# A change to a kernel

A Trainium2 kernel in Tile. Each change is traced through the code before it is run; then its result is given, and at the end why.

## The inputs

From the reference program:

~~~python
kernel_name = 'mk_macaron_d1_jaxref_r8_7cb82f'
~~~

The reference program's inputs, by name, type and shape:

~~~text
L0_attn_x: float32 [1, 2048, 128]
L0_attn_norm1_g: float32 [128]
L0_attn_norm1_b: float32 [128]
L0_attn_qkv_w: float32 [384, 128]
L0_attn_proj_w: float32 [128, 128]
L0_attn_proj_b: float32 [128]
L0_attn_norm2_g: float32 [128]
L0_attn_norm2_b: float32 [128]
L0_attn_fc1_w: float32 [512, 128]
L0_attn_fc1_b: float32 [512]
L0_attn_fc2_w: float32 [128, 512]
L0_attn_fc2_b: float32 [128]
L0_ffn_Wqkv: float32 [6, 128, 3072]
L0_ffn_q_scale: float32 [6, 64]
L0_ffn_k_scale: float32 [6, 64]
L0_ffn_Wo: float32 [6, 1024, 128]
L0_ffn_ln_g: float32 [6, 128]
L0_ffn_ln_b: float32 [6, 128]
L0_ffn_W1: float32 [6, 128, 682]
L0_ffn_b1: float32 [6, 682]
L0_ffn_W2: float32 [6, 341, 128]
L0_ffn_b2: float32 [6, 128]
~~~

## The kernel

This version passes the check below. Parts that the changes do not touch are left out, as marked.

~~~python
from contextlib import ExitStack
import concourse.bass as bass
import concourse.tile as tile
from concourse import mybir
from concourse._compat import with_exitstack
F32 = mybir.dt.float32
BF16 = mybir.dt.bfloat16
AF = mybir.ActivationFunctionType
ALU = mybir.AluOpType
AX = mybir.AxisListType
PSUM = bass.MemoryType.PSUM
P = 128
N = 2048
DEPTH = 6
HEADS = 16
DH = 64
INNER = HEADS * DH
WIN = 32
CH = 512
NCH = N // CH
AC = 256
NAC = N // AC
SQ = 64
SK = SQ + WIN
STEPS = 4
DI = 341
# ... lines 27 to 30 left out
def kernel_body(ctx: ExitStack, tc: tile.TileContext, a: dict, out: bass.AP):
    nc = tc.nc
    const = ctx.enter_context(tc.tile_pool(name="const", bufs=1))
# ... lines 34 to 36 left out
    rot = const.tile([P, 2, 3, AC], F32, name="rot")
    nc.sync.dma_start(rot.rearrange("p s r t -> p (s r t)"), a["rot"])
    qks = const.tile([P, DEPTH, 2, 2], F32, name="qks")
    nc.sync.dma_start(qks.rearrange("p l s h -> p (l s h)"), a["qks"])
    band = const.tile([P, 2, SK], BF16, name="band")
# ... lines 42 to 46 left out
    ident, hmask, sel_r, rot_m = (sq_consts[:, i, :] for i in range(4))
    sel = const.tile([P, 5, 32], F32, name="sel")
    nc.sync.dma_start(sel, a["sel"])
    lvec = const.tile([P, DEPTH, 9], F32, name="lvec")
# ... lines 51 to 57 left out
    xa = const.tile([P, N + 1], F32, name="xa")
    xf = const.tile([P, N + 1], F32, name="xf")
    for t in (xa, xf):
# ... lines 61 to 64 left out
    def halves(t0, n):
        return ((slice(0, 64), slice(t0, t0 + n)), (slice(64, P), slice(t0 + 1, t0 + n + 1)))
    def mean_var(pool, ps, src, xc, nm):
        mean_ps = ps(f"mean_{nm}")
        nc.tensor.matmul(mean_ps, mean_w, src, start=True, stop=True)
        nc.vector.tensor_tensor(xc, src, mean_ps, ALU.subtract)
        sq = pool.tile([P, CH], F32, tag="lnsq", name=f"lnsq_{nm}", bufs=1)
        nc.scalar.activation(sq, xc, AF.Square)
        return sq
    def variances(sq, var):
        for j in range(4):
            nc.tensor.matmul(
                var[:, j : j + 1], sq[:, j * P : (j + 1) * P], mean_w[:, 0:1],
                start=True, stop=True,
            )
    def broadcast(ps, rstd, nm):
        rb = ps(f"rb_{nm}")
        for j in range(4):
            nc.tensor.matmul(
                rb[:, j * P : (j + 1) * P],
                rstd[:, j : j + 1].to_broadcast([P, P]),
                ident,
                start=True,
                stop=True,
            )
        return rb
    def layernorm(pool, ps, src, name, put):
        xc = pool.tile([P, N], F32, tag="xc", name=f"xc_{name}", bufs=1)
        var_ps = ps(f"var_{name}")
        for c in range(NCH):
            sq = mean_var(pool, ps, src(c), xc[:, c * CH : (c + 1) * CH], f"{name}_{c}")
            variances(sq, var_ps[:, 4 * c : 4 * c + 4])
        rstd = pool.tile([P, 4 * NCH], F32, tag="rstd", name=f"rstd_{name}", bufs=2)
        nc.scalar.activation(rstd, var_ps[:, 0 : 4 * NCH], AF.Sqrt, bias=eps_ln)
        nc.vector.reciprocal(rstd, rstd)
        for c in range(NCH):
            rb = broadcast(ps, rstd[:, 4 * c : 4 * c + 4], f"{name}_{c}")
            put(c, xc[:, c * CH : (c + 1) * CH], rb)
    def ffn_module(m, last):
        with ExitStack() as st:
            wp = st.enter_context(tc.tile_pool(name=f"w{m}", bufs=1))
            def load_qk(l, g):
                w = wp.tile([P, 4, P], F32, tag=f"wqk{g}", name=f"wqk{g}_{m}_{l}")
                nc.sync.dma_start(w, a["Wqk"][l].rearrange("p (g f) -> p g f", g=4)[:, g, :]
                                  .rearrange("p (u f) -> p u f", u=4))
                return w
            def load_v(l, j):
                w = wp.tile([P, CH], F32, tag=f"wv{j}", name=f"wv{j}_{m}_{l}")
                nc.sync.dma_start(w, a["Wv"][l, :, j * CH : (j + 1) * CH])
                return w
            def load_o(l):
                w = wp.tile([P, 8, P], F32, tag="wo", name=f"wo_{m}_{l}")
                nc.sync.dma_start(w, a["Wo"][l].rearrange("(c p) f -> p c f", p=P))
                return w
            def load_ffn(l):
                w1 = wp.tile([P, 2, DI], F32, tag="w1", name=f"w1_{m}_{l}")
                w2 = wp.tile([P, 3, P], F32, tag="w2", name=f"w2_{m}_{l}")
                nc.sync.dma_start(w1, a["W1"][l].rearrange("p (s f) -> p s f", s=2))
                nc.sync.dma_start(
                    w2[:, 0:2, :], a["W2"][l, 0 : 2 * P, :].rearrange("(c p) f -> p c f", p=P)
                )
                nc.sync.dma_start(w2[0:LASTI, 2, :], a["W2"][l, 2 * P : DI, :])
                return w1, w2
            wqk = [load_qk(0, g) for g in range(4)]
            wv = [load_v(0, j) for j in range(2)]
            wo = load_o(0)
            wf = load_ffn(0)
            with ExitStack() as ln:
                lp = ln.enter_context(tc.tile_pool(name=f"ln{m}", bufs=2))
                lps = ln.enter_context(tc.tile_pool(name=f"lps{m}", bufs=4, space=PSUM))
                def put(c, xc, rb):
                    for rows, cols in halves(c * CH, CH):
                        nc.vector.tensor_tensor(xa[rows, cols], xc[rows], rb[rows], ALU.mult)
                layernorm(
                    lp,
                    lambda nm: lps.tile([P, CH], F32, tag="s", name=nm),
                    lambda c: xo[:, c * CH : (c + 1) * CH],
                    f"o{m}",
                    put,
                )
            work = st.enter_context(tc.tile_pool(name=f"work{m}", bufs=2))
            ps_sim = st.enter_context(tc.tile_pool(name=f"ps_sim{m}", bufs=3, space=PSUM))
            ps_small = st.enter_context(tc.tile_pool(name=f"ps_small{m}", bufs=4, space=PSUM))
            ps_ss = st.enter_context(tc.tile_pool(name=f"ps_ss{m}", bufs=1, space=PSUM))
# ... lines 149 to 199 stand in the diff
                if g == 0:
                    d["ss"] = ps_ss.tile([P, CH], F32, tag="ss", name=f"ss_{d['nm']}")
                for u in range(4):
# ... lines 203 to 209 stand in the diff
                d = chunk(l, c)
                t, j = divmod(i, 2)
                ti = 2 * c + t
                nm = f"{d['nm']}_{i}"
                if j == 0:
                    d["v", t] = work.tile([P, INNER], F32, tag="v", name=f"v_{nm}", bufs=2)
                v = d["v", t]
                ps = small(f"pv_{nm}")
                nc.tensor.matmul(ps, xa[:, ti * P : (ti + 1) * P], wv[j], start=True, stop=True)
# ... lines 219 to 252 stand in the diff
                        nt[:, 32 * t : 32 * t + 32], ss[:, t * P : (t + 1) * P], sel[:, 4, :],
                        start=True, stop=True,
                    )
                n = work.tile([P, 2, 2, HEADS], F32, tag="n", name=f"n_{nm}", bufs=1)
# ... lines 257 to 262 stand in the diff
                d["rq"] = rq
                rk = rnk[c % 2]
                nc.vector.reciprocal(
# ... lines 266 to 272 stand in the diff
                for t in range(2):
# ... lines 274 to 292 stand in the diff
                if c == 0:
                    nc.gpsimd.memset(first, 0.0)
                    return
                ps = small(f"pk_{d['nm']}")
                ps3 = ps[:, 0 : 8 * WIN].rearrange("p (h t) -> p h t", h=8)
                nc.tensor.matmul(
# ... lines 299 to 305 stand in the diff
                mask = band[:, 0 if 2 * c + t == 0 else 1, :].unsqueeze(1).to_broadcast([P, 4, SK])
                sims = [ps_sim.tile([P, CH], F32, tag="sim", name=f"sim_{nm}_{p}") for p in range(2)]
                sims = [s[:, 0 : 4 * SK].rearrange("p (i k) -> p i k", k=SK) for s in sims]
                for par in range(2):
                    nc.tensor.matmul(
                        sims[par], ident_b, mask, start=True, stop=False, skip_group_check=True
                    )
                for i in range(4):
                    for s in range(2):
                        for par in range(2):
                            rows = slice(64 * par, 64 * par + 64)
                            at = t * P + SQ * s
                            nc.tensor.matmul(
                                sims[par][SQ * s : SQ * s + SQ, i, :],
                                d["hq"][rows, 4 * h8 + i, at : at + SQ],
# ... lines 321 to 328 stand in the diff
                        st8[:, 0, par, :], sims[par], AX.X, ALU.max, negate=True
                    )
# ... lines 331 to 351 stand in the diff
                if par == 0:
                    d["eT", step] = work.tile([SK, 8, P], F32, tag="eT", name=f"eT_{nm}")
                te = small(f"te_{nm}_{par}")
                te3 = te.rearrange("p (i q) -> p i q", q=P)
                for i in range(4):
                    nc.tensor.transpose(te3[0:SK, i, :], d["e", step][:, par, i, :], ident)
                nc.vector.tensor_copy(d["eT", step][:, 4 * par : 4 * par + 4, :], te3[0:SK])
            def values(l, c, step):
                d = chunk(l, c)
                t, h8 = divmod(step, 2)
                nm = f"{d['nm']}_{step}"
                if h8 == 0:
                    d["oT", t] = work.tile([P, 8, P], F32, tag="oT", name=f"oT_{nm}", bufs=3)
                av = small(f"av_{nm}")
                av3 = av.rearrange("p (i q) -> p i q", q=P)
                for i in range(4):
                    for s in range(2):
                        for par in range(2):
                            h = 8 * h8 + 2 * i + par
                            nc.tensor.matmul(
                                av3[64 * par : 64 * par + 64, i, SQ * s : SQ * s + SQ],
                                d["vs", t][s][:, h * DH : (h + 1) * DH],
                                d["eT", step][:, 4 * par + i, SQ * s : SQ * s + SQ],
# ... lines 375 to 395 stand in the diff
                nm = f"{m}_{l}_{f}"
                t0 = f * CH
                xc = work.tile([P, CH], F32, tag="xc", name=f"xc_{nm}", bufs=1)
                sq = mean_var(work, small, xf[:, t0 : t0 + CH], xc, nm)
# ... lines 400 to 405 stand in the diff
                yield
                rb = broadcast(small, rstd, nm)
                nc.vector.tensor_tensor(xc, xc, rb, ALU.mult)
                nc.gpsimd.tensor_scalar(
                    xc, xc, lvec[:, l, 0:1], lvec[:, l, 1:2], ALU.mult, ALU.add
                )
                yield
                h = work.tile([P, 3, CH], F32, tag="h", name=f"h_{nm}", bufs=1)
                for j in range(3):
                    r = P if j < 2 else LASTI
                    ps = [small(f"pf_{nm}_{j}_{s}") for s in range(2)]
                    for s in (1, 0):
                        nc.tensor.matmul(
                            ps[s][:r], w1[:, s, j * P : j * P + r], xc, start=True, stop=True
                        )
                    gate = work.tile([P, CH], F32, tag="gate", name=f"gate_{nm}_{j}", bufs=1)
                    nc.scalar.activation(
                        gate[:r], ps[1][:r], AF.Gelu, bias=lvec[:r, l, 6 + j : 7 + j]
                    )
                    nc.vector.scalar_tensor_tensor(
# ... lines 426 to 432 stand in the diff
                    nc.tensor.matmul(
                        y, w2[:r, j, :], h[:r, j, :], start=(j == 0), stop=(j == 2)
                    )
                for rows, cols in halves(t0, CH):
                    nc.vector.scalar_tensor_tensor(
                        xa[rows, cols], y[rows], lvec[rows, l, 2:3], xf[rows, cols],
                        ALU.add, ALU.add,
                    )
                if l + 1 == DEPTH:
                    at = slice(t0, t0 + CH)
                    for rows, cols in halves(t0, CH):
                        nc.vector.scalar_tensor_tensor(
                            xo[rows, at], xa[rows, cols], 0.5, xo[rows, at], ALU.mult, ALU.add
                        )
                    if last:
                        nc.sync.dma_start(out[:, at], xo[:, at])
# ... lines 449 to 493 stand in the diff
            work = st.enter_context(tc.tile_pool(name="workl", bufs=2))
            ps_small = st.enter_context(tc.tile_pool(name="ps_l", bufs=7, space=PSUM))
            ps_kv = st.enter_context(tc.tile_pool(name="ps_kv", bufs=1, space=PSUM))
            x = xa
            def small(name):
                return ps_small.tile([P, CH], F32, tag="small", name=name)
            wqkv = wp.tile([P, 3 * P], F32, name="wl_qkv")
            nc.sync.dma_start(wqkv, a["qkv_wT"])
            wproj = wp.tile([P, P], F32, name="wl_proj")
            nc.sync.dma_start(wproj, a["proj_wT"])
            wf1 = wp.tile([P, HID], F32, name="wl_fc1")
            nc.sync.dma_start(wf1, a["fc1_wT"])
            wf2 = wp.tile([P, HID // P, P], F32, name="wl_fc2")
            nc.sync.dma_start(wf2, a["fc2_wT"].rearrange("(c p) f -> p c f", p=P))
            qT = wp.tile([P, N], F32, name="wl_qT")
            def elu1(dst, src, n, nm):
                lo = work.tile([P, CH], F32, tag="lo", name=f"lo_{nm}")
                lo = lo[:, 0:n]
                nc.vector.tensor_scalar(lo, src, 0.0, None, ALU.min)
                nc.scalar.activation(lo, lo, AF.Exp)
                nc.vector.scalar_tensor_tensor(dst, src, 0.0, lo, ALU.max, ALU.add)
            def put0(c, xc, rb):
                nc.vector.tensor_tensor(x[:, c * CH : (c + 1) * CH], xc, rb, ALU.mult)
            layernorm(work, small, lambda c: xo[:, c * CH : (c + 1) * CH], "ol", put0)
            kv_ps = ps_kv.tile([P, CH], F32, tag="kv", name="kv_ps")
            def put1(c, xc, rb):
                hn = work.tile([P, CH], F32, tag="hn", name=f"hn1_{c}")
                nc.vector.tensor_tensor(hn, xc, rb, ALU.mult)
                nc.gpsimd.tensor_scalar(hn, hn, avec[:, 0:1], avec[:, 1:2], ALU.mult, ALU.add)
                ps = small(f"plq_{c}")
                nc.tensor.matmul(ps, wqkv[:, 0:P], hn, start=True, stop=True)
                elu1(qT[:, c * CH : (c + 1) * CH], ps, CH, f"q{c}")
                for j in range(4):
                    ps = small(f"plkv_{c}_{j}")
                    nc.tensor.matmul(
                        ps[:, 0 : 2 * P], hn[:, j * P : (j + 1) * P], wqkv[:, P : 3 * P],
                        start=True, stop=True,
                    )
                    k = work.tile([P, P], F32, tag="lk", name=f"lk_{c}_{j}")
                    elu1(k, ps[:, 0:P], P, f"k{c}_{j}")
                    v = work.tile([P, P + 1], F32, tag="lv", name=f"lv_{c}_{j}")
                    nc.gpsimd.memset(v[:, P : P + 1], 1.0)
                    nc.scalar.copy(v[:, 0:P], ps[:, P : 2 * P])
                    first, final = c == 0 and j == 0, c == NCH - 1 and j == 3
                    nc.tensor.matmul(kv_ps[:, 0 : P + 1], k, v, start=first, stop=final)
            layernorm(work, small, lambda c: x[:, c * CH : (c + 1) * CH], "l1", put1)
            kv = wp.tile([P, P], F32, name="wl_kv")
            nc.vector.tensor_tensor(kv, kv_ps[:, 0:P], hmask, ALU.mult)
            ksum = wp.tile([P, 1], F32, name="wl_ksum")
            nc.vector.tensor_copy(ksum, kv_ps[:, P : P + 1])
            km = wp.tile([P, P], F32, name="wl_km")
            nc.vector.tensor_scalar(km, hmask, ksum, None, ALU.mult)
            for c in range(NCH):
                cols = slice(c * CH, (c + 1) * CH)
                num, den = small(f"pln_{c}"), small(f"pld_{c}")
                nc.tensor.matmul(num, kv, qT[:, cols], start=True, stop=True)
                nc.tensor.matmul(den, km, qT[:, cols], start=True, stop=True)
                z = work.tile([P, CH], F32, tag="z", name=f"z_{c}")
                nc.vector.tensor_scalar(z, den, 1e-6, None, ALU.add)
                nc.vector.reciprocal(z, z)
                nc.vector.tensor_tensor(z, num, z, ALU.mult)
                y = small(f"ply_{c}")
                nc.tensor.matmul(y, wproj, z, start=True, stop=True)
                nc.vector.scalar_tensor_tensor(
                    x[:, cols], y, avec[:, 2:3], x[:, cols], ALU.add, ALU.add
                )
            def put2(c, xc, rb):
                cols = slice(c * CH, (c + 1) * CH)
                hn = work.tile([P, CH], F32, tag="hn", name=f"hn2_{c}")
                nc.vector.tensor_tensor(hn, xc, rb, ALU.mult)
                nc.gpsimd.tensor_scalar(hn, hn, avec[:, 3:4], avec[:, 4:5], ALU.mult, ALU.add)
                h = work.tile([P, HID // P, CH], F32, tag="lh", name=f"lh_{c}")
                for j in range(HID // P):
                    ps = small(f"pl1_{c}_{j}")
                    nc.tensor.matmul(ps, wf1[:, j * P : (j + 1) * P], hn, start=True, stop=True)
                    nc.scalar.activation(h[:, j, :], ps, AF.Gelu, bias=avec[:, 6 + j : 7 + j])
                y = small(f"pl2_{c}")
                for j in range(HID // P):
                    nc.tensor.matmul(
                        y, wf2[:, j, :], h[:, j, :], start=(j == 0), stop=(j == HID // P - 1)
                    )
                res = work.tile([P, CH], F32, tag="res", name=f"res_{c}")
                nc.vector.scalar_tensor_tensor(
                    res, y, avec[:, 5:6], x[:, cols], ALU.add, ALU.add
                )
                nc.gpsimd.tensor_tensor(xo[:, cols], xo[:, cols], res, ALU.add)
            layernorm(work, small, lambda c: x[:, c * CH : (c + 1) * CH], "l2", put2)
    def no_earlier():
        nc.gpsimd.memset(xa[64:P, 0:1], 0.0)
# ... lines 583 to 586 left out
def _shape_constants():
# ... lines 588 to 592 left out
    t = np.arange(AC, dtype=np.float64)[None, :]
    ang = inv[:, None] * t
    scale = base[:, None] ** ((t - AC // 2) / (WIN // 2))
    cos, sin = np.cos(ang), np.sin(ang)
    rot = np.stack(
        [
            np.stack([8.0 * cos * scale, 8.0 * sin * scale, -8.0 * sin * scale], 1),
            np.stack([cos / scale, sin / scale, -sin / scale], 1),
# ... lines 601 to 603 left out
    rot = np.tile(rot.reshape(32, -1), (4, 1)).astype(np.float32)
    back = base ** (AC / (WIN // 2))
    c, s = np.diag(back * np.cos(AC * inv)), np.diag(back * np.sin(AC * inv))
    one = np.block([[c, -s], [s, c]])
    rot_m = np.kron(np.eye(2), one)
    i, j = np.arange(SQ)[:, None], np.arange(SK)[None, :]
    near = (j >= i) & (j <= i + WIN)
    usual = np.concatenate([near, near], 0)
    first = np.concatenate([near & (j >= WIN), near], 0)
    band = np.where(np.stack([first, usual], 1), 0.0, -(2.0**100)).astype(ml_dtypes.bfloat16)
    r = np.arange(P)
    sel_r = (r[:, None] % 32 == r[None, :] // 32).astype(np.float64)
    squares = np.stack(
        [r[:, None] == r[None, :], r[:, None] // 8 == r[None, :] // 8, sel_r, rot_m], 1
# ... lines 618 to 624 left out
    return {
        "rot": rot,
# ... lines 627 to 631 left out
def _laid_out(i):
# ... lines 633 to 637 left out
    qk = w[:, :, : 2 * INNER].reshape(DEPTH, P, 2, 4, 4, 2, 32)
    a["Wqk"] = qk.transpose(0, 1, 3, 2, 5, 4, 6).reshape(DEPTH, P, 2 * INNER)
    a["Wv"] = w[:, :, 2 * INNER :]
    a["Wo"] = g["L0_ffn_Wo"]
    a["W1"], a["W2"] = g["L0_ffn_W1"], g["L0_ffn_W2"]
    qks = np.stack([g["L0_ffn_q_scale"], g["L0_ffn_k_scale"]], 1).reshape(DEPTH, 2, 2, 32)
    a["qks"] = np.tile(qks.transpose(3, 0, 1, 2).reshape(32, -1), (4, 1))
    b1 = np.zeros((DEPTH, 6, P), np.float32)
    for s in range(2):
        for j in range(3):
            r = P if j < 2 else LASTI
            at = s * DI + j * P
            b1[:, 3 * s + j, :r] = g["L0_ffn_b1"][:, at : at + r]
# ... lines 651 to 674 left out
~~~

## The check

Each version is built for the chip and then run in the instruction-level simulator with its race detector on. The run must end, and the outputs must be finite and agree with the reference within bounds. A version can fail by a data race, a semaphore race, a deadlock, NaN or inf, wrong values, a read of memory that it has not written, or a refusal by the build. The simulator fills memory that was never written with NaN and refuses most reads of bytes that still belong to an earlier tile. Tile gives a tile its slot at its first write; tiles of one tag take their slots in the order in which the code first writes them, while other ready work may be reordered; a deadlock over slots is found when the kernel is built.

## Change 1, to the kernel above

~~~diff
--- before.py
+++ after.py
@@ -149,51 +149,47 @@
             def small(name):
                 return ps_small.tile([P, CH], F32, tag="small", name=name)
             tabs = {}
-            def tables(l):
-                t = work.tile([P, 2, 4, AC], F32, tag="tab", name=f"tab_{m}_{l}")
-                for s in range(2):
-                    for i, (r, half) in enumerate(((0, 0), (1, 0), (2, 1), (0, 1))):
-                        nc.gpsimd.tensor_scalar(
-                            t[:, s, i, :], rot[:, s, r, :], qks[:, l, s, half : half + 1],
-                            None, ALU.mult,
-                        )
-                tabs[l] = t
+            def tables(l, s):
+                t = work.tile([P, 4, AC], F32, tag="tab", name=f"tab{s}_{m}_{l}", bufs=3)
+                for i, (r, half) in enumerate(((0, 0), (1, 0), (2, 1), (0, 1))):
+                    nc.gpsimd.tensor_scalar(
+                        t[:, i, :], rot[:, s, r, :], qks[:, l, s, half : half + 1], None, ALU.mult
+                    )
+                tabs[l, s] = t
             chunks = {}
             def chunk(l, c):
                 if (l, c) not in chunks:
                     chunks[l, c] = {"nm": f"{m}_{l}_{c}"}
                 return chunks[l, c]
-            def project(l, c, g):
+            def project(l, c, g, s):
                 d = chunk(l, c)
                 nm = f"{d['nm']}_{g}"
-                if g == 0:
-                    for s in "qk":
-                        d[s] = work.tile([P, 2, 4, AC], F32, tag=f"ab{s}", name=f"ab{s}_{nm}", bufs=1)
-                    d["sq"] = {}
+                if g == 0 and s == 0:
+                    d["q"] = work.tile([P, 2, 4, AC], F32, tag="abq", name=f"abq_{nm}", bufs=1)
+                if g % 2 == 0 and s == 1:
+                    d["k", g // 2] = work.tile(
+                        [P, 2, 2, AC], F32, tag="abk", name=f"abk_{nm}", bufs=3
+                    )
                 xs = xa[:, c * AC : (c + 1) * AC]
-                sqs = []
-                for s in range(2):
-                    ps = small(f"p{s}_{nm}")
-                    ps3 = ps.rearrange("p (u t) -> p u t", u=2)
-                    for u in range(2):
-                        nc.tensor.matmul(
-                            ps3[:, u, :], wqk[g][:, 2 * s + u, :], xs, start=True, stop=True
-                        )
-                    prod = work.tile([P, 2, 2, AC], F32, tag="prod", name=f"prod{s}_{nm}", bufs=2)
-                    nc.vector.tensor_tensor(
-                        prod,
-                        ps3.unsqueeze(2).to_broadcast([P, 2, 2, AC]),
-                        tabs[l][:, s].rearrange("p (u v) t -> p u v t", u=2),
-                        ALU.mult,
-                    )
-                    sq = work.tile([P, 2, AC], F32, tag="sq", name=f"sq{s}_{nm}", bufs=4)
-                    nc.scalar.activation(sq, ps3, AF.Square)
-                    sqs.append(sq)
-                    nc.gpsimd.tensor_tensor(
-                        d["qk"[s]][:, :, g, :], prod[:, 0], prod[:, 1], ALU.add
-                    )
-                d["sq"][g] = sqs
-                if c == NAC - 1 and l + 1 < DEPTH:
+                ps = small(f"p{s}_{nm}")
+                ps3 = ps.rearrange("p (u t) -> p u t", u=2)
+                for u in range(2):
+                    nc.tensor.matmul(
+                        ps3[:, u, :], wqk[g][:, 2 * s + u, :], xs, start=True, stop=True
+                    )
+                prod = work.tile([P, 2, 2, AC], F32, tag="prod", name=f"prod{s}_{nm}", bufs=2)
+                nc.vector.tensor_tensor(
+                    prod,
+                    ps3.unsqueeze(2).to_broadcast([P, 2, 2, AC]),
+                    tabs[l, s].rearrange("p (u v) t -> p u v t", u=2),
+                    ALU.mult,
+                )
+                sq = work.tile([P, 2, AC], F32, tag="sq", name=f"sq{s}_{nm}", bufs=4)
+                nc.scalar.activation(sq, ps3, AF.Square)
+                d["sq", g, s] = sq
+                to = d["q"][:, :, g, :] if s == 0 else d["k", g // 2][:, :, g % 2, :]
+                nc.gpsimd.tensor_tensor(to, prod[:, 0], prod[:, 1], ALU.add)
+                if c == NAC - 1 and s == 1 and l + 1 < DEPTH:
                     wqk[g] = load_qk(l + 1, g)
             def square_sums(l, c, g):
                 d = chunk(l, c)
@@ -203,7 +199,7 @@
                     nc.tensor.matmul(
                         d["ss"][32 * u : 32 * u + 32, 0:AC],
                         sel[:, g, :],
-                        d["sq"][g][u // 2][:, u % 2, :],
+                        d["sq", g, u // 2][:, u % 2, :],
                         start=(g == 0), stop=(g == 3),
                     )
             def values_proj(l, c, i):
@@ -219,34 +215,52 @@
                 nc.scalar.copy(v[:, j * CH : (j + 1) * CH], ps)
                 if c == NAC - 1 and t == 1 and l + 1 < DEPTH:
                     wv[j] = load_v(l + 1, j)
-                if j == 1:
-                    ve = work.tile([SK, INNER], F32, tag="ve", name=f"ve_{nm}", bufs=2)
-                    vo = work.tile([SK, INNER], F32, tag="vo", name=f"vo_{nm}", bufs=2)
-                    if ti == 0:
-                        nc.gpsimd.memset(ve[0:WIN, :], 0.0)
-                    else:
-                        vp = d["v", 0] if t else chunks[l, c - 1]["v", 1]
-                        nc.sync.dma_start(ve[0:WIN, :], vp[96:P, :])
-                    nc.sync.dma_start(ve[WIN:SK, :], v[0:64, :])
-                    nc.sync.dma_start(vo, v[WIN:P, :])
-                    d["vs", t] = (ve, vo)
-            def gather(l, c, s):
-                d = chunk(l, c)
-                off = 0 if s == "q" else WIN
-                h = work.tile([P, 8, off + AC], F32, tag=f"h{s}", name=f"h{s}_{d['nm']}")
-                d["h" + s] = h
+            def values_windows(l, c, t):
+                d = chunk(l, c)
+                ti = 2 * c + t
+                nm = f"{d['nm']}_{t}"
+                v = d["v", t]
+                ve = work.tile([SK, INNER], F32, tag="ve", name=f"ve_{nm}", bufs=2)
+                vo = work.tile([SK, INNER], F32, tag="vo", name=f"vo_{nm}", bufs=2)
+                if ti == 0:
+                    nc.gpsimd.memset(ve[0:WIN, :], 0.0)
+                else:
+                    vp = d["v", 0] if t else chunks[l, c - 1]["v", 1]
+                    nc.sync.dma_start(ve[0:WIN, :], vp[96:P, :])
+                nc.sync.dma_start(ve[WIN:SK, :], v[0:64, :])
+                nc.sync.dma_start(vo, v[WIN:P, :])
+                d["vs", t] = (ve, vo)
+            def gather_q(l, c):
+                d = chunk(l, c)
+                h = work.tile([P, 8, AC], F32, tag="hq", name=f"hq_{d['nm']}")
+                d["hq"] = h
                 for j in range(4):
                     for u in range(2):
                         r = 64 * (j % 2) + 32 * u
                         nc.sync.dma_start(
-                            h[r : r + 32, j // 2 :: 2, off:],
-                            d[s][32 * j : 32 * j + 32, u],
+                            h[r : r + 32, j // 2 :: 2, :], d["q"][32 * j : 32 * j + 32, u]
                         )
-            def norms(l, c):
+            def gather_k(l, c, g2):
+                d = chunk(l, c)
+                if g2 == 0:
+                    d["hk"] = work.tile([P, 8, WIN + AC], F32, tag="hk", name=f"hk_{d['nm']}")
+                for j in range(4):
+                    for u in range(2):
+                        r = 64 * (j % 2) + 32 * u
+                        first = 4 * g2 + j // 2
+                        nc.sync.dma_start(
+                            d["hk"][r : r + 32, first : first + 3 : 2, WIN:],
+                            d["k", g2][32 * j : 32 * j + 32, u],
+                        )
+            def norms_a(l, c):
                 d = chunk(l, c)
                 nm = d["nm"]
                 ss = work.tile([P, AC], F32, tag="ss", name=f"sss_{nm}", bufs=1)
                 nc.vector.tensor_copy(ss, d["ss"][:, 0:AC])
+                d["sss"] = ss
+            def norms_b(l, c):
+                d = chunk(l, c)
+                nm, ss = d["nm"], d["sss"]
                 nt = small(f"nt_{nm}")
                 for t in range(2):
                     nc.tensor.matmul(
@@ -257,6 +271,10 @@
                 nc.vector.tensor_scalar(
                     n.rearrange("p t s h -> p (t s h)"), nt[:, 0:64], 1e-24, None, ALU.max
                 )
+                d["n"] = n
+            def norms_c(l, c):
+                d = chunk(l, c)
+                nm, n = d["nm"], d["n"]
                 nc.scalar.activation(n, n, AF.Sqrt)
                 rq = work.tile([P, 2, HEADS], F32, tag="rq", name=f"rq_{nm}", bufs=2)
                 nc.vector.reciprocal(rq, n[:, :, 0, :])
@@ -266,7 +284,7 @@
                     rk.rearrange("p t (g r) -> p t g r", g=4)[:, :, :, 0:4],
                     n[:, :, 1, :].rearrange("p t (g j) -> p t g j", g=4),
                 )
-            def scale_keys(l, c):
+            def spread_norms(l, c):
                 d = chunk(l, c)
                 nm = d["nm"]
                 rt = small(f"rt_{nm}")
@@ -274,19 +292,22 @@
                     nc.tensor.transpose(rt[:, t * P : (t + 1) * P], rnk[c % 2][:, t, :], ident)
                 rts = work.tile([P, AC], F32, tag="rts", name=f"rts_{nm}", bufs=1)
                 nc.vector.tensor_copy(rts, rt[:, 0:AC])
-                for g2 in range(2):
-                    rs = [small(f"r_{nm}_{2 * g2 + i}") for i in range(2)]
-                    for i in range(2):
-                        rows = slice(32 * (2 * g2 + i), 32 * (2 * g2 + i) + 32)
-                        nc.tensor.matmul(
-                            rs[i][:, 0:AC], sel_r[rows, :], rts[rows, :], start=True, stop=True
-                        )
-                    for i in range(2):
-                        k = d["k"][:, :, 2 * g2 + i, :]
-                        nc.vector.tensor_tensor(
-                            k, k, rs[i][:, 0:AC].unsqueeze(1).to_broadcast([P, 2, AC]), ALU.mult
-                        )
-                gather(l, c, "k")
+                d["rts"] = rts
+            def scale_keys(l, c, g2):
+                d = chunk(l, c)
+                nm, rts = d["nm"], d["rts"]
+                rs = [small(f"r_{nm}_{2 * g2 + i}") for i in range(2)]
+                for i in range(2):
+                    rows = slice(32 * (2 * g2 + i), 32 * (2 * g2 + i) + 32)
+                    nc.tensor.matmul(
+                        rs[i][:, 0:AC], sel_r[rows, :], rts[rows, :], start=True, stop=True
+                    )
+                for i in range(2):
+                    k = d["k", g2][:, :, i, :]
+                    nc.vector.tensor_tensor(
+                        k, k, rs[i][:, 0:AC].unsqueeze(1).to_broadcast([P, 2, AC]), ALU.mult
+                    )
+                gather_k(l, c, g2)
             def earlier_keys(l, c):
                 d = chunk(l, c)
                 first = d["hk"][:, :, 0:WIN]
@@ -299,7 +320,7 @@
                     ps3, rot_m, chunks[l, c - 1]["hk"][:, :, AC:], start=True, stop=True
                 )
                 nc.scalar.copy(first, ps3)
-            def probabilities(l, c, step):
+            def similarities(l, c, step):
                 d = chunk(l, c)
                 t, h8 = divmod(step, 2)
                 nm = f"{d['nm']}_{step}"
@@ -321,8 +342,9 @@
                                 d["hk"][rows, 4 * h8 + i, at : at + SK],
                                 start=False, stop=True, skip_group_check=True,
                             )
-                e = work.tile([P, 2, 4, SK], F32, tag="e", name=f"e_{nm}", bufs=3)
+                d["sims", step] = sims
                 st8 = work.tile([P, 2, 2, 4], F32, tag="st8", name=f"st8_{nm}", bufs=3)
+                d["st8", step] = st8
                 rq = d["rq"][:, t, 8 * h8 : 8 * h8 + 8].rearrange("p (i r) -> p r i", r=2)
                 for par in range(2):
                     nc.vector.tensor_reduce(
@@ -331,21 +353,32 @@
                     nc.vector.tensor_tensor(
                         st8[:, 0, par, :], st8[:, 0, par, :], rq[:, par, :], ALU.mult
                     )
-                    for i in range(4):
-                        nc.scalar.activation(
-                            e[:, par, i, :], sims[par][:, i, :], AF.Exp,
-                            bias=st8[:, 0, par, i : i + 1],
-                            scale=rq[:, par, i : i + 1],
-                            accum_out=st8[:, 1, par, i : i + 1],
-                        )
+            def exponentials(l, c, step, par):
+                d = chunk(l, c)
+                t, h8 = divmod(step, 2)
+                if par == 0:
+                    d["e", step] = work.tile(
+                        [P, 2, 4, SK], F32, tag="e", name=f"e_{d['nm']}_{step}", bufs=3
+                    )
+                e, st8 = d["e", step], d["st8", step]
+                rq = d["rq"][:, t, 8 * h8 : 8 * h8 + 8].rearrange("p (i r) -> p r i", r=2)
+                for i in range(4):
+                    nc.scalar.activation(
+                        e[:, par, i, :], d["sims", step][par][:, i, :], AF.Exp,
+                        bias=st8[:, 0, par, i : i + 1],
+                        scale=rq[:, par, i : i + 1],
+                        accum_out=st8[:, 1, par, i : i + 1],
+                    )
+            def normalised(l, c, step):
+                d = chunk(l, c)
+                st8 = d["st8", step]
                 nc.vector.reciprocal(st8[:, 1], st8[:, 1])
-                ef = e.rearrange("p r i k -> p (r i) k")
+                ef = d["e", step].rearrange("p r i k -> p (r i) k")
                 nc.gpsimd.tensor_tensor(
                     ef, ef,
                     st8[:, 1].rearrange("p r i -> p (r i)").unsqueeze(2).to_broadcast([P, 8, SK]),
                     ALU.mult,
                 )
-                d["e", step] = e
             def transposed(l, c, step, par):
                 d = chunk(l, c)
                 nm = f"{d['nm']}_{step}"
@@ -375,21 +408,18 @@
                                 start=True, stop=True,
                             )
                 nc.scalar.copy(d["oT", t][:, 4 * h8 : 4 * h8 + 4, :], av3)
-            def output(l, c):
+            def output(l, c, t):
                 nonlocal wo
                 d = chunk(l, c)
-                y = small(f"y_{d['nm']}")
-                for t in range(2):
-                    for i in range(8):
-                        nc.tensor.matmul(
-                            y[:, t * P : (t + 1) * P], wo[:, i, :], d["oT", t][:, i, :],
-                            start=(i == 0), stop=(i == 7),
-                        )
-                for rows, cols in halves(c * AC, AC):
-                    nc.vector.tensor_tensor(xf[rows, cols], y[rows, 0:AC], xa[rows, cols], ALU.add)
-                if c == NAC - 1 and l + 1 < DEPTH:
+                y = small(f"y_{d['nm']}_{t}")
+                for i in range(8):
+                    nc.tensor.matmul(
+                        y[:, 0:P], wo[:, i, :], d["oT", t][:, i, :], start=(i == 0), stop=(i == 7)
+                    )
+                for rows, cols in halves(c * AC + t * P, P):
+                    nc.vector.tensor_tensor(xf[rows, cols], y[rows, 0:P], xa[rows, cols], ALU.add)
+                if t == 1 and c == NAC - 1 and l + 1 < DEPTH:
                     wo = load_o(l + 1)
-                chunks.pop((l, c - 2), None)
             def feed_forward(l, f):
                 nonlocal wf
                 w1, w2 = wf
@@ -400,6 +430,7 @@
                 yield
                 var = small(f"var_{nm}")
                 variances(sq, var)
+                yield
                 rstd = work.tile([P, 4], F32, tag="rstd", name=f"rstd_{nm}", bufs=2)
                 nc.scalar.activation(rstd, var[:, 0:4], AF.Sqrt, bias=eps_ln)
                 nc.vector.reciprocal(rstd, rstd)
@@ -426,7 +457,7 @@
                         h[:r, j, :], ps[0][:r], lvec[:r, l, 3 + j : 4 + j], gate[:r],
                         ALU.add, ALU.mult,
                     )
-                yield
+                    yield
                 y = small(f"yf_{nm}")
                 for j in range(3):
                     r = P if j < 2 else LASTI
@@ -449,45 +480,54 @@
                 elif f == NCH - 1:
                     wf = load_ffn(l + 1)
             plan = {}
-            def at(step, fn, *args):
-                plan.setdefault(step, []).append((fn, args))
+            def at(step, pos, fn, *args):
+                plan.setdefault(step, []).append((pos, len(plan[step]) if step in plan else 0, fn, args))
             def more(gen):
                 next(gen, None)
             per = STEPS * NAC
             for l in range(DEPTH):
                 for c in range(NAC):
                     t0 = per * l + STEPS * c
+                    if c == 0:
+                        at(t0 - 9, 46, tables, l, 0)
+                        at(t0 - 7, 46, tables, l, 1)
+                    for g in range(4):
+                        for s in range(2):
+                            at(t0 - 6 + g, 20 + 10 * s, project, l, c, g, s)
+                        at(t0 - 3 + g, 50, values_proj, l, c, g)
+                        at(t0 - 6 + g, 70, square_sums, l, c, g)
+                    for t in range(2):
+                        at(t0 - 2 + 2 * t, 62, values_windows, l, c, t)
+                    at(t0 - 2, 1, gather_q, l, c)
+                    at(t0 - 2, 2, norms_a, l, c)
+                    at(t0 - 2, 15, norms_b, l, c)
+                    at(t0 - 2, 65, norms_c, l, c)
+                    at(t0 - 1, 5, spread_norms, l, c)
+                    at(t0 - 1, 15, scale_keys, l, c, 0)
+                    at(t0 - 1, 35, scale_keys, l, c, 1)
+                    at(t0 - 1, 56, earlier_keys, l, c)
                     for s in range(STEPS):
-                        at(t0 + s, probabilities, l, c, s)
-            for l in range(DEPTH):
-                for c in range(NAC):
-                    t0 = per * l + STEPS * c
-                    if c == 0:
-                        at(max(t0 - 16, -8), tables, l)
-                    for g in range(4):
-                        at(t0 - 6 + g, project, l, c, g)
-                        at(t0 - 6 + g, values_proj, l, c, g)
-                        at(t0 - 5 + g, square_sums, l, c, g)
-                    at(t0 - 2, gather, l, c, "q")
-                    at(t0 - 2, norms, l, c)
-                    at(t0 - 1, scale_keys, l, c)
-                    at(t0 - 1, earlier_keys, l, c)
-                    for s in range(STEPS):
-                        at(t0 + s + 1, transposed, l, c, s, 0)
-                        at(t0 + s + 1, transposed, l, c, s, 1)
-                        at(t0 + s + 1, values, l, c, s)
-                    at(t0 + STEPS + 1, output, l, c)
+                        at(t0 + s, 10, similarities, l, c, s)
+                        at(t0 + s, 12, exponentials, l, c, s, 0)
+                        at(t0 + s, 25, exponentials, l, c, s, 1)
+                        at(t0 + s, 45, normalised, l, c, s)
+                        at(t0 + s + 1, 40, transposed, l, c, s, 0)
+                        at(t0 + s + 1, 41, transposed, l, c, s, 1)
+                        at(t0 + s + 1, 60, values, l, c, s)
+                    for t in range(2):
+                        at(t0 + 3 + 2 * t, 55, output, l, c, t)
                 for f in range(NCH):
                     gen = feed_forward(l, f)
-                    for i in range(5):
-                        at(per * l + 8 * f + 10 + i, more, gen)
-            order = [
-                square_sums, gather, norms, scale_keys, earlier_keys, probabilities,
-                tables, project, values_proj, transposed, output, more, values,
-            ]
-            for step in sorted(plan):
-                for fn, args in sorted(plan[step], key=lambda it: order.index(it[0])):
-                    fn(*args)
+                    t0 = per * l + 8 * f
+                    for step, pos in (
+                        (10, 57), (11, 57), (11, 66), (12, 57),
+                        (14, 57), (16, 57), (18, 57), (20, 57),
+                    ):
+                        at(t0 + step, pos, more, gen)
+            with tc.manual_schedule():
+                for step in sorted(plan):
+                    for _, _, fn, args in sorted(plan[step], key=lambda it: it[:2]):
+                        fn(*args)
     def linear_module():
         with ExitStack() as st:
             wp = st.enter_context(tc.tile_pool(name="wl", bufs=1))
~~~

### Trace

1. Hunks in order.
- `tables(l, s)`: two tiles of tag `tab`, bufs=3, 4 KiB per partition each; was one 8 KiB tile, bufs=2.
- `project(l, c, g, s)`: one half per call; q in `abq` (bufs=1), k in `abk` (bufs=3, two g each); squares under `d["sq", g, s]`.
- `square_sums`: new key.
- `values_windows`, `gather_q`, `gather_k`, `norms_a/b/c`, `spread_norms`, `scale_keys(.., g2)`: pieces split off.
- `similarities`, `exponentials`, `normalised`: `probabilities` cut in three.
- `output(l, c, t)`: one `small` bank per t; the `chunks.pop` is gone.
- `feed_forward`: two yield changes.
- Plan: explicit positions, executed inside `tc.manual_schedule()`.

2. Base numbers. `per = STEPS * NAC` = 32; chunk (l,c) has t0 = 32l+4c. Calls within a step run by `(pos, insertion index)`.

3. Does `tab` have a slot when written? Layer 0 writes at steps -9 and -7, layer 1 at 23 and 25 (pos 46). The tile at 25 is the fourth and takes s0 of layer 0, last read by `project(0,7,3,0)` at step 25, pos 20. That comes earlier. Layer 2 at 55 takes s1 of layer 0, last read at 25, pos 30. First reads are at t0-6. Closed.

4. q and k tiles. `abq` is written at t0-6..t0-3, read by `gather_q` at t0-2 pos 1, and the next chunk first writes at t0-2 pos 20. `abk`: k0(c) at t0-6, k1(c) at t0-4, k0(c+1) at t0-2 in the third slot; k1(c+1) at t0 needs k0(c), released after `scale_keys(l, c, 0)` at t0-1 pos 15. Closed. Index check: `first : first + 3 : 2` gives 4g2+j//2 and that plus 2, the positions `j // 2 :: 2` gave for g = 2g2 and 2g2+1.

5. Norms. `square_sums` at pos 70 follows both projects of its g (20 and 30); the last is at t0-3, before `norms_a` at t0-2 pos 2; the next `ss` begins at t0-2 pos 70. `norms_b` (15) and `norms_c` (65) precede `spread_norms` at t0-1 pos 5. `rq` has two slots: rq(c+2) at t0+6, rq(c) last read at t0+3. All ordered.

6. Values. v(c,0) is written at t0-3 and t0-2 pos 50, windowed at t0-2 pos 62; v(c,1) at t0-1 takes v(c-1,1), whose rows 96:P were read at t0-2. ve(c+1,0) at t0+2 pos 62 takes ve(c,0), last read by `values` at t0+2 pos 60. Two positions of margin, but ordered.

7. Attention. `similarities` takes two of three `sim` banks at pos 10; `exponentials` finishes at 25, before the next step's pos 10. `normalised` at 45 precedes `transposed` next step at 40. `output(t)` at t0+3+2t pos 55 follows both `values` of that t (t0+1+2t and t0+2+2t, pos 60). `wo` is reloaded at 32l+33, and next used at 32l+35. Closed.

8. `feed_forward` segments. The printed yields are: after `mean_var`, after `variances`, before `rb`, after the gpsimd `tensor_scalar`, and one per j: seven yields, eight segments, eight calls. Offsets: 10, 11, 11, 12, 14 (j=0), 16 (j=1), 18 (j=2), 20 (y).
`xf` for f=0 is complete at step 9 (`output(l,1,1)`); the first segment reads at 10. `xa` from f=0 is written at 20; `project(l+1,0)` reads at 26. Fine. f=1 begins at 18: `xc` (bufs=1) of f=0 is last read in the j=2 segment at 18, pos 57, inserted earlier, so it precedes. `h` of f=0 is read at 20, f=1 writes at 22. Fine.

9. Does the overlap cross a layer? f=3 of layer l has t0 = 32l+24, so its segments run 34..44. f=0 of layer l+1 has t0 = 32l+32, so it starts at 42. The old plan ran f=3 at 34..38 and the next f=0 from 42: no overlap. The weights ride on this. `w1, w2 = wf` stands at the head of the generator body, so it executes at the first `next`, at step 32l+42. `wf = load_ffn(l + 1)` stands in the tail, after y with no yield printed between, under `elif f == NCH - 1`; it executes in the eighth segment, step 32l+44. Hence f=0 of layer l+1 binds layer l's `w1` and `w2`.

10. What follows for l=0. At step 44 `load_ffn(1)` creates new `w1` and `w2` in `wp`, `bufs=1`, same tags, and writes them by `nc.sync.dma_start`. The old `w1` still has readers to come: the j segments of (1, f=0) at steps 46, 48, 50; the old `w2` is read at step 52. A tile's slot is released only after all its accessors, and the new tile needs that one slot at its first write. So the DMA traced at step 44 must wait for matmuls traced at 46..52.

11. Could those matmuls run anyway while the DMA waits? The code's order is held by `manual_schedule`, so the write cannot simply be moved behind step 52. Even taken as queues: the load sits on the sync queue, ahead of `gather_q(1, 4)` at step 46 (t0=48), `gather_k` at 47 and `values_windows`, all `nc.sync.dma_start`. `similarities(1, 4, 0)` at step 48 on TensorE needs that hq and hk, and it precedes the j=1 (step 48, pos 57), j=2 and y matmuls on the same in-order engine. The sync queue waits for TensorE, TensorE waits for the sync queue: a cycle.

12. Would it instead be wrong values? If the stale tile could be read, layer l+1's first 512 tokens would use layer l's weights, which is wrong as well; but the slot wait is met first.

13. Remaining places. PSUM is 3+4+1 banks, unchanged. `tab` falls 16 to 12 KiB, `abq`+`abk` rise 16 to 20: even. The split matmuls and GpSimd operands keep the same memories; GpSimd touches no PSUM here (`prod` and `e` are SBUF). `wqk[g]` is reloaded at 32l+22+g, next read at 32l+26+g; `wv[j]` at 32l+27+j, next read from 32l+29. Both are in order; only `wf` is not.

14. Weighing. Attention and projections close. The stretched feed-forward is certain in the order that `manual_schedule` pins: the one-slot `w1`/`w2` is rewritten at 44 while its old tile has readers at 46..52, which the in-order sync and TensorE queues hold behind it. Forecast: a deadlock over the `w1`/`w2` slot, found at build; finite wrong values are the lesser alternative.

Verdict before the run: it deadlocks (chance of passing: 4 in 100).

### Result

The version deadlocked.

~~~text
DeadlockException: Deadlock detected!
Tile w1_0_1_5698 (needed by I-5700, InstDMACopy from kernel.py::122) is waiting for a slot of tag 'w1' of pool 'w0' (bufs=1); all of that tag's slots are held by w1_0_0_108.
Tile v_0_1_4_0_5802 (needed by I-5805, InstTensorCopy from kernel.py::215) is waiting for a slot of tag 'v' of pool 'work0' (bufs=2); all of that tag's slots are held by v_0_1_3_0_5306, v_0_1_3_2_5574.
Tile te_0_1_3_1_0_5909 (needed by I-5910, InstMatmult from kernel.py::390) is waiting for a slot of tag 'small' of pool 'ps_small0' (bufs=4); all of that tag's slots are held by av_0_1_3_0_5818, p0_0_1_5_0_5887, p1_0_1_5_0_5900, pv_0_1_4_0_5803.
Tile abq_0_1_5_0_5886 (needed by I-5894, InstTensorTensor from kernel.py::191) is waiting for a slot of tag 'abq' of pool 'work0' (bufs=1); all of that tag's slots are held by abq_0_1_4_0_5390.
If the tiles on a line above must be live at the same time, raise bufs= for their tag or give some of them another tag.
  line 711, in kernel: with tile.TileContext(nc) as tc:
~~~

## Trying a fix

Steps 9 and 10 found it: `w1_0_1_5698` is the `load_ffn(1)` tile of step 44, and the holder `w1_0_0_108` is the layer-0 tile that generator (1, f=0) bound at 42. The unpack must follow that reload and precede the first weight use at 46.

~~~diff
--- before.py
+++ after.py
@@ -423,5 +423,4 @@
             def feed_forward(l, f):
                 nonlocal wf
-                w1, w2 = wf
                 nm = f"{m}_{l}_{f}"
                 t0 = f * CH
@@ -442,4 +441,5 @@
                 )
                 yield
+                w1, w2 = wf
                 h = work.tile([P, 3, CH], F32, tag="h", name=f"h_{nm}", bufs=1)
                 for j in range(3):
~~~

The unpack now runs in the fifth segment, at 32l+46 for the next layer's f=0, after the reload at 32l+44. Old `w1` is last read at 42 and old `w2` at 44, just before the load, so neither DMA waits on later work. No tile or byte is added. The remaining risk is a second fault in the new plan or left-out lines; the recounted `v`, `abq`, `small` and `h` lifetimes close, so passing is likely. Chance of passing: 88 in 100.

The patched version passed the check.

The run confirms that binding after the reload removes the slot wait and that no second fault shows in the check; the patched version was not run on a chip. `load_ffn` issues three DMAs, one for `w1` and two for `w2`, and none of them waits on later work. The patch cures the fault: layer 1's first block now reads layer 1's weights. No position of the plan moves, so nothing of the change or its overlap is given up. `wqk`, `wv` and `wo` are looked up at each call and need no mending.

## Why change 1 failed

The rule is the message's: a tile waits until its tag has a free slot, so with `bufs=1` no reader of the old tile may be held behind the write of the new one. Before the change the plan protected these lines: it ran `f` = 3 of layer 0 at steps 34 to 38, reload included, and the next layer's bind came at step 42.

On a chip. The build stops while the instructions are being ordered, so no program exists and nothing reaches a chip.

The trace in hindsight. Step 9 decided it: the bind at 32l+42 precedes the load at 32l+44. Step 10 turns that into the one-slot wait. Step 11 reasons its cycle through `similarities` at step 48; the message points to an earlier stall, through `v` at step 45 and `small` at step 46, likely both behind the same load on the sync queue. The result settles the alternative of step 12: the slot wait is met first, and the wrong weights were not run. The patched version does not have them, since its bind at 46 follows the load at 44.

To carry over. When a plan stretches a generator so that one layer's last call falls after the next layer's first, compare the step at which each generator binds a shared handle with the step that reloads it, and check that, in a one-buffer tag, no reader of the old tile comes after the reload.
